# A change to a kernel

A Trainium2 kernel in raw Bass. Each change is traced through the code before it is run; then its result is given, and at the end why.

## The inputs

The reference program's inputs, by name, type and shape:

~~~text
L0_attn_x: float32 [2, 2048, 256]
L0_attn_qkv_w: float32 [256, 768]
L0_attn_qkv_b: float32 [768]
L0_attn_out_w: float32 [256, 256]
L0_attn_out_b: float32 [256]
L0_ffn_g1: float32 [256]
L0_ffn_be1: float32 [256]
L0_ffn_mix_w: float32 [256, 256]
L0_ffn_mix_b: float32 [256]
L0_ffn_g2: float32 [256]
L0_ffn_be2: float32 [256]
L0_ffn_router_w: float32 [256, 8]
L0_ffn_w1: float32 [8, 256, 1024]
L0_ffn_b1: float32 [8, 1024]
L0_ffn_w2: float32 [8, 1024, 256]
L0_ffn_b2: float32 [8, 256]
~~~

## The kernel

This version passes the check below. Parts that the changes do not touch are left out, as marked.

~~~python
import concourse.bass as bass
from concourse import mybir
from contextlib import ExitStack
F32 = mybir.dt.float32
BF16 = mybir.dt.bfloat16
I32 = mybir.dt.int32
U32 = mybir.dt.uint32
ALU = mybir.AluOpType
ACT = mybir.ActivationFunctionType
AX = mybir.AxisListType
B, S, D = 2, 2048, 256
H, HD = 16, 16
E, F = 8, 1024
P = 128
BH = B * H
T = B * S
NT = T // P
KT = S // P
QC = S // 512
KC = D // P
GT = 4
GROUPS = NT // GT
PARTS = 3
# ... lines 24 to 26 left out
ROWS_M = ROWS + PARTS
EPS = 1e-5
GAP = 110.0
REGION = T + P
ROW = D + 2
TILES = 72
class Mem:
    def __init__(self, nc, stack):
        self.nc, self.stack = nc, stack
    def sb(self, name, shape, dtype):
        return self.stack.enter_context(self.nc.sbuf_tensor(name, shape, dtype))
    def ps(self, name, shape, dtype=F32):
        return self.stack.enter_context(self.nc.psum_tensor(name, shape, dtype))
    def sem(self, name):
        return self.stack.enter_context(self.nc.semaphore(name))
class Chain:
    def __init__(self, engine, sem, base=0):
        self.engine, self.sem, self.base, self.n = engine, sem, base, 0
    def then(self, instruction):
# ... lines 46 to 79 stand in the diff
                    nc.gpsimd.memset(tile[:, :], 0.0).then_inc(filled, 1)
                pool.wait_ge(filled, 2)
                for tile in (keep["identity"], keep["identity16"]):
                    nc.gpsimd.affine_select(out=tile[:, :], in_=tile[:, :], compare_op=ALU.not_equal, fill=1.0,
                                            base=0, pattern=[[-1, P]], channel_multiplier=1)
def project(nc, dram, keep, hi_all, squares, key_sum):
    with ExitStack() as stack:
        m = Mem(nc, stack)
        raw = m.sb("qkv_raw", [P, KC + 1, H * 3 * HD], F32)
        trig = m.sb("trig", [P, 2, H, HD // 2], F32)
        rot_a = m.sb("rot_a", [P, KC + 1, H, HD // 2], F32)
# ... lines 91 to 94 left out
        x_in = m.sb("x_in", [P, 2, GT, D], F32)
        xT = m.sb("xT", [P, 2, KC, 512], F32)
        lower = m.sb("qk_lower", [P, 4, PARTS - 1, 512], BF16)
        rest = m.sb("qk_rest", [P, 4, 512], F32)
        p_x = [m.ps(f"p_x{i}", [P, 512]) for i in range(KC)]
        p_qk = [m.ps(f"p_qk{i}", [P, 512]) for i in range(4)]
        p_v = [m.ps(f"p_v{i}", [P, 2, D]) for i in range(2)]
        loaded_w = m.sem("pj_loaded_w")
        loaded_x = [m.sem(f"pj_loaded_x{i}") for i in range(2)]
# ... lines 104 to 107 left out
        x_turned = m.sem("pj_x_turned")
        xT_ready = [m.sem(f"pj_xT_ready{i}") for i in range(KC)]
# ... lines 110 to 116 left out
        stored = [m.sem(f"pj_stored{i}") for i in range(4)]
        x_rows = dram["x"].rearrange("b s c -> (b s) c")
        identity, v_all = keep["identity"], keep["v_all"]
        with nc.Block() as block:
            def store_parts(sp, b, c):
                for ft in range(4):
# ... lines 123 to 125 left out
                    sp.dma_start(dram["qk"][ft // 2][0, rows, cols], hi_all[:, ft, bass.ds(b * S + c * 512, 512)]
                                 ).then_inc(stored[ft], 16)
                    sp.dma_start(dram["qk"][ft // 2][1:, rows, cols].rearrange("t r n -> r t n"), lower[:, ft, :, :]
                                 ).then_inc(stored[ft], 16)
            @block.sync
            def _(sp):
                sp.dma_start(raw[:, 0:KC, :], dram["qkv_w"].rearrange("(s p) n -> p s n", p=P)).then_inc(loaded_w, 16)
                sp.dma_start(raw[:, KC, :], dram["qkv_b"].partition_broadcast(P)).then_inc(loaded_w, 16)
                sp.dma_start(trig[:, :, :, :].rearrange("p t h j -> p (t h j)"),
                             dram["trig"].partition_broadcast(P)).then_inc(loaded_w, 16)
                sp.sem_inc(x_turned, 4)
                for i in range(4):
                    sp.sem_inc(stored[i], 32)
                with sp.Fori(0, B) as b:
                    for c in range(QC):
                        g = b * QC + c
                        sp.wait_ge(x_turned, b * (2 * QC) + 2 * c + 2)
                        sp.dma_start(x_in[:, c % 2, :, :],
                                     x_rows[bass.ds(g * 512, 512), :].rearrange("(a p) n -> p a n", p=P)
                                     ).then_inc(loaded_x[c % 2], 16)
# ... lines 146 to 149 left out
                for i in range(4):
                    sp.wait_ge(stored[i], 32 * (GROUPS + 1))
            @block.vector
            def _(dve):
# ... lines 154 to 176 left out
                dve.sem_inc(rest_ready, 4)
                dve.sem_inc(xT_ready[1], 1)
                dve.sem_inc(v_ready, 2)
                with dve.Fori(0, B) as b:
                    for c in range(QC):
                        g = b * QC + c
                        dve.wait_ge(x_turned, b * (2 * QC) + 2 * c + 2 + 4)
                        nc.vector.tensor_copy(xT[:, c % 2, 1, :], p_x[1][:, :]).then_inc(xT_ready[1], 1)
# ... lines 185 to 200 left out
            def _(act):
                act.sem_inc(xT_ready[0], 1)
                act.wait_ge(bias_ready, 1)
                with act.Fori(0, B) as b:
                    for c in range(QC):
                        act.wait_ge(x_turned, b * (2 * QC) + 2 * c + 1 + 4)
                        nc.scalar.activation(xT[:, c % 2, 0, :], p_x[0][:, :], ACT.Identity
                                             ).then_inc(xT_ready[0], 1)
                        for ft in range(5):
# ... lines 210 to 216 left out
                            if ft > 0:
                                at = b * (4 * QC) + 4 * c + ft - 1
                                act.wait_ge(rest_ready, at + 1 + 4)
                                act.wait_ge(stored[ft - 1], b * (32 * QC) + 32 * c + 32)
# ... lines 221 to 223 left out
            def _(pool):
                pool.sem_inc(lo_ready, 4)
                with pool.Fori(0, B) as b:
                    for c in range(QC):
                        for ft in range(4):
                            pool.wait_ge(mid_ready, b * (4 * QC) + 4 * c + ft + 1)
                            nc.gpsimd.tensor_tensor(lower[:, ft, 1, :], rest[:, ft, :], lower[:, ft, 0, :],
                                                    ALU.subtract).then_inc(lo_ready, 1)
                            hi = hi_all[:, ft, bass.ds(b * S + c * 512, 512)]
                            nc.gpsimd.tensor_tensor(squares[:, ft, bass.ds(b * S + c * 512, 512)], hi, hi, ALU.mult)
            @block.tensor
            def _(pe):
# ... lines 236 to 240 left out
                with pe.Fori(0, B) as b:
                    for c in range(QC):
                        pe.wait_ge(loaded_x[c % 2], b * (8 * QC) + 16 * (c // 2 + 1))
                        for kc in range(KC):
                            pe.wait_ge(xT_ready[kc], b * QC + c + 1)
# ... lines 246 to 248 left out
                            last.then_inc(x_turned, 1)
                        for kc in range(KC):
                            pe.wait_ge(xT_ready[kc], b * QC + c + 2)
# ... lines 252 to 265 left out
def load_head(engine, dram, bh, q_rows, k_rows, loaded):
    for n, (part_q, part_k) in enumerate(zip(Q_ORDER, K_ORDER)):
        rows = slice(n * HD, (n + 1) * HD)
        engine.dma_start(q_rows[rows, :], dram["qk"][0][part_q, bass.ds(bh * HD, HD), :]).then_inc(loaded, 16)
        engine.dma_start(k_rows[rows, :], dram["qk"][1][part_k, bass.ds(bh * HD, HD), :]).then_inc(loaded, 16)
def maxima(nc, dram, keep):
    with ExitStack() as stack:
# ... lines 273 to 280 left out
        turned = m.sb("mx_turned", [PARTS * KT, P], BF16)
        p_s = [m.ps(f"mx_s{i}", [P, S]) for i in range(2)]
        loaded = m.sem("mx_loaded")
        scored = m.sem("mx_scored")
        reduced = m.sem("mx_reduced")
        split = m.sem("mx_split")
# ... lines 287 to 289 left out
        stored = m.sem("mx_stored")
        p_turn = p_s[0][:, 0:P // 2].bitcast(BF16)
        with nc.Block() as block:
            @block.sync
            def _(sp):
                wide = sp.value_load(keep["wide"][0:1, 0:1], min_val=0, max_val=P)
                with sp.If(wide > 0):
                    sp.sem_inc(stored, 16)
                    sp.sem_inc(parts_turned, 1)
                    with sp.Fori(0, BH) as bh:
                        sp.wait_ge(parts_turned, bh + 1)
                        load_head(sp, dram, bh, q_rows, k_rows, loaded)
                        sp.wait_ge(row_ready, bh + 1)
                        sp.dma_start(dram["negmax"][bass.ds(bh, 1), :, :].rearrange("o t (a n) -> (o t a) n", n=P),
                                     turned[:, :]).then_inc(stored, 16)
                    sp.wait_ge(stored, 16 * (BH + 1))
            @block.tensor
            def _(pe):
                wide = pe.value_load(keep["wide"][0:1, 0:1], min_val=0, max_val=P)
                with pe.If(wide > 0):
                    with pe.Fori(0, BH) as bh:
                        pe.wait_ge(loaded, (bh + 1) * (16 * 12))
                        for qt in range(KT):
                            if qt >= 2:
                                pe.wait_ge(reduced, bh * KT + qt - 1)
                            for c in range(QC):
                                last = nc.tensor.matmul(p_s[qt % 2][:, c * 512:(c + 1) * 512],
                                                        q_rows[0:ROWS, qt * P:(qt + 1) * P],
                                                        k_rows[0:ROWS, c * 512:(c + 1) * 512], start=True, stop=True)
                            last.then_inc(scored, 1)
                        pe.wait_ge(parts_ready, bh + 1)
                        nc.tensor.transpose(p_turn, columns[:, :],
                                            keep["identity16"][:, :]).then_inc(parts_turned, 1)
                        pe.wait_ge(row_ready, bh + 1)
            @block.vector
            def _(dve):
                wide = dve.value_load(keep["wide"][0:1, 0:1], min_val=0, max_val=P)
                with dve.If(wide > 0):
                    nc.vector.memset(columns[:, :], 0.0)
                    with dve.Fori(0, BH) as bh:
                        steps = Chain(dve, split, bh * 4)
                        for qt in range(KT):
                            dve.wait_ge(scored, bh * KT + qt + 1)
                            nc.vector.tensor_reduce(negmax[:, qt:qt + 1], p_s[qt % 2][:, :], AX.X, ALU.max, negate=True
                                                    ).then_inc(reduced, 1)
                        dve.wait_ge(reduced, bh * KT + KT)
                        dve.wait_ge(parts_turned, bh + 1)
                        steps.then(nc.vector.tensor_copy(parts[:, 0, :], negmax[:, :]))
                        steps.then(nc.vector.tensor_tensor(rest1[:, :], negmax[:, :], parts[:, 0, :], ALU.subtract))
                        steps.then(nc.vector.tensor_copy(parts[:, 1, :], rest1[:, :]))
                        steps.then(nc.vector.tensor_tensor(rest2[:, :], rest1[:, :], parts[:, 1, :], ALU.subtract))
                        nc.vector.tensor_copy(parts[:, 2, :], rest2[:, :]).then_inc(parts_ready, 1)
                        dve.wait_ge(parts_turned, bh + 2)
                        dve.wait_ge(stored, bh * 16 + 16)
                        nc.vector.tensor_copy(turned[:, :], p_turn[0:PARTS * KT, :]).then_inc(row_ready, 1)
def bounds(nc, dram, keep, hi_all, squares, key_sum):
    with ExitStack() as stack:
# ... lines 347 to 357 left out
        ones = m.sb("bd_ones", [P, P], BF16)
        p_q = m.ps("bd_pq", [P, S])
        p_k = m.ps("bd_pk", [P, S])
        filled = m.sem("bd_filled")
        selected = m.sem("bd_selected")
        zeroed = m.sem("bd_zeroed")
        step = m.sem("bd_step")
# ... lines 365 to 373 left out
        stored = m.sem("bd_stored")
        with nc.Block() as block:
            @block.gpsimd
            def _(pool):
                nc.gpsimd.memset(select[:, :, :], 1.0).then_inc(filled, 1)
                for kc in range(KC):
                    pool.wait_ge(filled, 2 * kc + 1)
                    nc.gpsimd.affine_select(out=select[:, kc, :], in_=select[:, kc, :], compare_op=ALU.is_ge,
                                            fill=0.0, base=P * kc, pattern=[[-HD, 32]], channel_multiplier=1
                                            ).then_inc(filled, 1)
                    pool.wait_ge(filled, 2 * kc + 2)
                    nc.gpsimd.affine_select(out=select[:, kc, :], in_=select[:, kc, :], compare_op=ALU.is_ge,
                                            fill=0.0, base=HD - 1 - P * kc, pattern=[[HD, 32]],
                                            channel_multiplier=-1).then_inc(filled, 1)
                pool.wait_ge(filled, 5)
                pool.sem_inc(selected, 1)
            @block.sync
            def _(sp):
                sp.wait_ge(zeroed, 1)
                sp.dma_start(dram["negmax"][:, 1:, :].rearrange("h t n -> h (t n)"), zeros[:, :]).then_inc(stored, 16)
                sp.wait_ge(mid_ready, 1)
                for b in range(B):
                    sp.dma_start(dram["negmax"][b * H:(b + 1) * H, 0, :], negmid[32 * b:32 * b + H, :]
                                 ).then_inc(stored, 16)
                sp.wait_ge(stored, 16 * (1 + B))
            @block.tensor
            def _(pe):
# ... lines 401 to 418 left out
                nc.tensor.matmul(p_q[:, 0:1], ones[:, :], narrow[:, :], start=True, stop=True).then_inc(counted, 1)
            @block.scalar
            def _(act):
                act.wait_ge(longest_ready, 1)
                act.wait_ge(q_normed, B)
                nc.scalar.activation(bound[:, :], p_q[0:R, :], ACT.Sqrt, scale=longest[:, 0:1]
                                     ).then_inc(bound_ready, 1)
            @block.vector
            def _(dve):
                v = nc.vector
                steps = Chain(dve, step)
                v.memset(zeros[:, :].bitcast(U32), 0).then_inc(zeroed, 1)
# ... lines 431 to 458 left out
    for _ in range(4):
# ... lines 460 to 466 left out
        last = dve.bn_stats(w["stats"][:, a, :], inp[:, a, :])
# ... lines 468 to 478 left out
        last = dve.tensor_scalar(out[:, a, :], inp[:, a, :], w["rstd"][:, a:a + 1], w["shift"][:, a:a + 1],
                                 ALU.mult, ALU.add)
# ... lines 481 to 487 left out
def attend_and_route(nc, dram, keep):
# ... lines 489 to 493 left out
    RING = 4
# ... lines 495 to 497 left out
    with ExitStack() as stack:
# ... lines 499 to 516 left out
        x_in = m.sb("rt_x_in", [P, GT, D], F32)
# ... lines 518 to 522 left out
        turned = m.sb("rt_turned", [P, KC, 512], F32)
# ... lines 524 to 540 left out
        ones = m.sb("rt_ones", [P, P], BF16)
# ... lines 542 to 546 left out
        scratch = {"iota_e": iota_e, "iota_t": m.sb("rt_iota_t", [P, TILES], F32),
                   "tiles_i": m.sb("rt_tiles_i", [P, E], I32), "last": m.sb("rt_last", [P, 1], F32),
                   "tile": m.sb("rt_tile", [P, TILES], F32), "row": m.sb("rt_row", [P, TILES], F32),
                   "passed": m.sb("rt_passed", [P, TILES, E], F32)}
# ... lines 551 to 553 left out
        ones_ready = m.sem("at_ones_ready")
# ... lines 555 to 558 left out
        weighed = m.sem("at_weighed")
        o_copied = m.sem("at_o_copied")
        rden_ready = m.sem("at_rden_ready")
        small_done = m.sem("at_small_done")
# ... lines 563 to 568 stand in the diff
        x_biased = m.sem("rt_x_biased")
        norm1_ready = m.sem("rt_norm1_ready")
        total_ready = m.sem("rt_total_ready")
        x2_ready = m.sem("rt_x2_ready")
# ... lines 573 to 594 left out
        with nc.Block() as block:
            @block.sync
            def _(sp):
# ... lines 598 to 602 left out
                def load_q(b, c, q, unit):
                    u = q % 2
                    sp.wait_ge(scored, unit * NG + NG)
                    cols = bass.ds(c * 512, 512)
# ... lines 607 to 613 left out
                def load_x(i):
                    sp.wait_ge(x_biased, i + 1)
                    sp.dma_start(x_in[:, :, :], x_rows[bass.ds(i * 512, 512), :].rearrange("(a p) n -> p a n", p=P)
                                 ).then_inc(loaded_x, 16)
                sp.sem_inc(scored, 2 * NG)
                load_k(0, 0)
                load_q(0, 0, 0, 0)
                sp.wait_ge(ones_ready, 1)
# ... lines 622 to 627 left out
                for dst, src in ((out_w, "out_w"), (mix_w, "mix_w"), (router_w, "router_w")):
                    sp.dma_start(dst[:, :, :], dram[src].rearrange("(s p) n -> p s n", p=P)).then_inc(loaded_w, 16)
                for name in rows:
                    sp.dma_start(rows[name][:, :], dram[name].partition_broadcast(P)).then_inc(loaded_w, 16)
# ... lines 632 to 637 stand in the diff
                    load_x(c)
                for q in range(UNITS):
                    sp.wait_ge(scored, 2 * NG + (QC - 1) * NB + (q + 1) * NG)
                    load_k(1, q)
                    load_q(1, 0, q, QC * UNITS + q)
                load_x(QC)
                with sp.Fori(1, QC) as c:
                    for q in range(UNITS):
                        load_q(1, c, q, (c + QC) * UNITS + q)
                    load_x(c + QC)
# ... lines 648 to 658 stand in the diff
                    end = sp.value_load(keep["ends"][0:1, e:e + 1], min_val=0, max_val=E * REGION - P)
                    sp.dma_start(dram["rows_in"][bass.ds(end, P), 0:D], zero_rows[:, :]).then_inc(padded, 16)
# ... lines 661 to 666 stand in the diff
                    pool.wait_ge(weighed, unit * NG + NG)
                    nc.gpsimd.tensor_copy(v_one[heads[1] % 2][:, :, :, 0:HD],
                                          v_all[:, bass.ds(heads[0] * H + heads[1] * QUAD, QUAD), :, :]
                                          ).then_inc(v_copied, 1)
                def route(i, q):
                    if q == 0:
                        pool.wait_ge(loaded_x, i * 16 + 16)
                        pool.wait_ge(kept_stored, i * 16 + 16)
                        nc.gpsimd.tensor_tensor(total[:, :, :], x_in[:, :, :], spread("out_b"), ALU.add
# ... lines 676 to 689 left out
                    if q == 3:
# ... lines 691 to 699 left out
                        pool.sem_inc(sent, 1)
                g = nc.gpsimd
                g.memset(ones[:, :], 1.0).then_inc(constants_ready, 1)
                pool.wait_ge(constants_ready, 1)
                g.affine_select(out=lower[:, :], in_=ones[:, :], compare_op=ALU.is_gt, fill=0.0, base=0,
                                pattern=[[1, P]], channel_multiplier=-1).then_inc(constants_ready, 1)
# ... lines 706 to 717 left out
                pool.sem_inc(weighed, 2 * NG)
# ... lines 719 to 723 left out
                pool.sem_inc(kept, 1)
                pool.sem_inc(sent, 1)
                pool.sem_inc(x_biased, 1)
                pool.sem_inc(kept_stored, 16)
# ... lines 728 to 738 left out
            def _(act):
                def exponentials(i, routed):
                    for n in range(NB):
                        width = 512 * len(chunks(n % NG))
                        act.wait_ge(scored, i * NB + n + 1 + 2 * NG)
                        act.wait_ge(weighed, i * NB + n + 1 - RING + 2 * NG)
# ... lines 745 to 764 left out
            def _(pe):
# ... lines 766 to 794 left out
                def turn(src, kc, job):
# ... lines 796 to 863 left out
                pe.sem_inc(o_copied, 1)
                pe.sem_inc(small_read, 1)
                pe.wait_ge(ones_ready, 1)
# ... lines 867 to 879 left out
            def _(dve):
# ... lines 881 to 887 left out
                def head_output(i, q, job):
# ... lines 889 to 899 left out
                    dve.sem_inc(small_read, 1)
                def route(i, q, steps, job):
                    def turned_half(kc):
                        job.arrived()
                        v.tensor_copy(turned[:, kc, :], small[:, :]).then_inc(small_read, 1)
# ... lines 905 to 922 left out
                    if q == 1:
# ... lines 924 to 928 left out
                        dve.sem_inc(x2_ready, 1)
# ... lines 930 to 935 left out
                    if q == 2:
# ... lines 937 to 943 left out
                        dve.sem_inc(shifted, 1)
                        dve.sem_inc(small_read, 1)
# ... lines 946 to 970 left out
                    if q == 3:
# ... lines 972 to 976 left out
                        dve.sem_inc(small_read, 1)
# ... lines 978 to 985 left out
                v.memset(k_rows[ROWS:ROWS_M, 0:QUAD, :], 1.0).then_inc(ones_ready, 1)
                dve.wait_ge(constants_ready, 8)
                v.tensor_scalar(carry[:, :], iota_e[:, :], float(REGION), None, ALU.mult).then_inc(carry_ready, 1)
                dve.wait_ge(carry_ready, 1)
                dve.sem_inc(doubled, 1)
# ... lines 991 to 1009 left out
def plan(nc, dve, carry, keep, scratch, made, mapped):
    v = nc.vector
    steps = Chain(dve, made)
    iota_e, iota_t = scratch["iota_e"], scratch["iota_t"]
    count, tiles_i, tiles, cum, cum2, last, tile = (scratch[n] for n in (
        "count", "tiles_i", "tiles", "cum", "cum2", "last", "tile"))
    passed, row = scratch["passed"], scratch["row"]
    steps.then(v.tensor_copy(keep["ends"][:, :], carry[:, :]))
    steps.then(v.scalar_tensor_tensor(count[:, :], iota_e[:, :], -float(REGION), carry[:, :], ALU.mult, ALU.add))
# ... lines 1019 to 1028 left out
    steps.then(v.tensor_tensor(passed[:, :, :], cum[:, :].unsqueeze(1).broadcast_to([P, TILES, E]),
                               tile[:, :].unsqueeze(2).broadcast_to([P, TILES, E]), ALU.is_le))
    steps.then(v.tensor_reduce(row[:, :], passed[:, :, :], AX.X, ALU.add))
    steps.then(v.tensor_copy(keep["tile_expert"][:, :], row[:, :]))
    steps.then(v.tensor_scalar(count[:, :], tiles[:, :], -float(P), float(REGION), ALU.mult, ALU.add))
    steps.then(v.tensor_tensor(passed[:, :, :], passed[:, :, :],
                               count[:, :].unsqueeze(1).broadcast_to([P, TILES, E]), ALU.mult))
    steps.then(v.tensor_reduce(row[:, :], passed[:, :, :], AX.X, ALU.add))
    steps.then(v.scalar_tensor_tensor(row[:, :], tile[:, :], float(P), row[:, :], ALU.mult, ALU.add))
# ... lines 1038 to 1071 stand in the diff
        y_seen = m.sem("ex_y_seen")
        identity, w1, w2 = keep["identity"], keep["w1"], keep["w2"]
# ... lines 1074 to 1099 stand in the diff
                        nc.gpsimd.indirect_dma_start(
                            out=dram["rows_out"], in_=y[:, r % 2, :], in_offset=None,
                            out_offset=bass.IndirectOffsetOnAxis(ap=x_in[:, r, D:D + 1].bitcast(U32), axis=0)
                        ).then_inc(scattered, 16)
                        pool.wait_ge(scattered, i * 16 + 16)
                        pool.wait_ge(y_seen, i + 1)
                        nc.gpsimd.tensor_tensor(spare[:, 1:2], y[:, r % 2, 0:1], y[:, r % 2, 1:2], ALU.add
# ... lines 1107 to 1141 stand in the diff
                for r in range(RING):
                    tile(TILES // RING - 1, r, True)
            @block.tensor
            def _(pe):
                def turn_x(turn, r, i, first=False):
                    pe.wait_ge(loaded_x[r], turn * 16 + 16)
                    if not first:
                        pe.wait_ge(xT_ready, i)
                    for kc in range(KC):
# ... lines 1151 to 1203 stand in the diff
                for r in range(RING):
                    tile(TILES // RING - 1, r, True)
def combine(nc, dram, keep):
    with ExitStack() as stack:
# ... lines 1208 to 1213 left out
        loaded = [m.sem(f"cb_loaded{u}") for u in range(2)]
        halved = m.sem("cb_halved")
        added = m.sem("cb_added")
        step = m.sem("cb_step")
        normed = m.sem("cb_normed")
        stored = [m.sem(f"cb_stored{u}") for u in range(2)]
        STEPS = LN_STEPS
        out_rows = dram["out"].rearrange("b s c -> (b s) c")
        with nc.Block() as block:
            @block.sync
            def _(sp):
                sp.sem_inc(added, 2)
                with sp.Fori(0, GROUPS // 2) as pair:
                    for u in range(2):
                        g = pair * 2 + u
                        sp.wait_ge(added, g + 1)
                        for n, src in enumerate((dram["kept"][bass.ds(g * 512, 512), :],
                                                 dram["rows_out"][bass.ds(g * 512, 512), :],
                                                 dram["rows_out"][bass.ds(g * 512 + T, 512), :])):
                            sp.dma_start(got[:, u, n, :, :], src.rearrange("(a p) n -> p a n", p=P)
                                         ).then_inc(loaded[u], 16)
            @block.gpsimd
            def _(pool):
                with pool.Fori(0, GROUPS // 2) as pair:
                    for u in range(2):
                        pool.wait_ge(added, pair * 2 + u + 1)
                        pool.wait_ge(loaded[u], pair * 48 + 48)
                        nc.gpsimd.tensor_tensor(half[:, u, :, :], got[:, u, 0, :, :], got[:, u, 1, :, :], ALU.add
                                                ).then_inc(halved, 1)
            @block.vector
            def _(dve):
                v = nc.vector
                with dve.Fori(0, GROUPS // 2) as pair:
                    for u in range(2):
                        g = pair * 2 + u
                        steps = Chain(dve, step, g * STEPS)
                        dve.wait_ge(halved, g + 1)
                        v.tensor_tensor(total[:, :, :], half[:, u, :, :], got[:, u, 2, :, :], ALU.add
                                        ).then_inc(added, 1)
                        dve.wait_ge(added, g + 3)
                        dve.wait_ge(stored[u], pair * 16 + 16)
                        layer_norm(v, steps, out[:, u, :, :], total, w)
                        assert steps.n == STEPS, steps.n
            @block.scalar
            def _(act):
                for u in range(2):
                    act.sem_inc(stored[u], 16)
                with act.Fori(0, GROUPS // 2) as pair:
                    for u in range(2):
                        g = pair * 2 + u
                        act.wait_ge(step, (g + 1) * STEPS)
                        act.dma_start(out_rows[bass.ds(g * 512, 512), :].rearrange("(a p) n -> p a n", p=P),
                                      out[:, u, :, :]).then_inc(stored[u], 16)
                for u in range(2):
                    act.wait_ge(stored[u], 16 * (GROUPS // 2 + 1))
def program(nc, dram):
    with ExitStack() as stack:
        m = Mem(nc, stack)
        keep = {
            "identity": m.sb("identity", [P, P], F32),
            "identity16": m.sb("identity16", [P, P], BF16),
            "ends": m.sb("ends", [P, E], I32),
            "tile_expert": m.sb("tile_expert", [P, TILES], I32),
# ... lines 1277 to 1290 stand in the diff
            squares = keep["w1_place"][:, 2 * T:4 * T].bitcast(BF16).rearrange("p (k n) -> p k n", k=4)
            key_sum = f.sb("key_sum", [P, KC, GROUPS], F32)
            project(nc, dram, keep, hi_all, squares, key_sum)
            bounds(nc, dram, keep, hi_all, squares, key_sum)
# ... lines 1295 to 1298 left out
_NAMES = {'x': 'L0_attn_x', 'qkv_w': 'L0_attn_qkv_w', 'qkv_b': 'L0_attn_qkv_b', 'out_w': 'L0_attn_out_w',
          'out_b': 'L0_attn_out_b', 'g1': 'L0_ffn_g1', 'be1': 'L0_ffn_be1', 'mix_w': 'L0_ffn_mix_w',
          'mix_b': 'L0_ffn_mix_b', 'g2': 'L0_ffn_g2', 'be2': 'L0_ffn_be2', 'router_w': 'L0_ffn_router_w',
          'w1': 'L0_ffn_w1', 'b1': 'L0_ffn_b1', 'w2': 'L0_ffn_w2', 'b2': 'L0_ffn_b2'}
# ... lines 1303 to 1307 left out
def kernel(**inputs):
# ... lines 1309 to 1313 left out
    arrays, dram = {}, {}
    for short, name in _NAMES.items():
        arrays["in_" + short] = _np.ascontiguousarray(inputs[name])
    arrays["in_trig"] = _trig_table()
    for name, a in arrays.items():
        dram[name[3:]] = nc.dram_tensor(name, a.shape, _mybir.dt.from_np(a.dtype), kind="ExternalInput").ap()
# ... lines 1320 to 1326 stand in the diff
    program(nc, dram)
    r = _run(nc, [arrays], core_ids=[0])
    return r.results[0]["out_0"]
~~~

## The check

Each version is built for the chip and then run in the instruction-level simulator with its race detector on. The run must end, and the outputs must be finite and agree with the reference within bounds. A version can fail by a data race, a semaphore race, a deadlock, NaN or inf, wrong values, a read of memory that it has not written, or a refusal by the build. The simulator fills memory that was never written with NaN and refuses most reads of bytes that still belong to an earlier tile.

## Change 1, to the kernel above

~~~diff
--- before.py
+++ after.py
@@ -46,34 +46,11 @@
         instruction.then_inc(self.sem, 1)
         self.n += 1
         self.engine.wait_ge(self.sem, self.base + self.n)
-def constants(nc, dram, keep):
+def constants(nc, keep):
     with ExitStack() as stack:
         m = Mem(nc, stack)
-        b_in = m.sb("co_b_in", [E, F + D], F32)
-        b_rest = m.sb("co_b_rest", [E, F + D], F32)
-        b_parts = m.sb("co_b_parts", [E, PARTS, F + D], BF16)
         filled = m.sem("co_filled")
-        loaded = m.sem("co_loaded")
-        step = m.sem("co_step")
-        split = m.sem("co_split")
-        stored = m.sem("co_stored")
         with nc.Block() as block:
-            @block.sync
-            def _(sp):
-                sp.dma_start(b_in[:, 0:F], dram["b1"]).then_inc(loaded, 16)
-                sp.dma_start(b_in[:, F:], dram["b2"]).then_inc(loaded, 16)
-                sp.wait_ge(split, 1)
-                sp.dma_start(dram["b_parts"].rearrange("t e n -> e t n"), b_parts[:, :, :]).then_inc(stored, 16)
-                sp.wait_ge(stored, 16)
-            @block.vector
-            def _(dve):
-                v = nc.vector
-                steps = Chain(dve, step)
-                dve.wait_ge(loaded, 32)
-                steps.then(v.tensor_copy(b_parts[:, 0, :], b_in[:, :]))
-                steps.then(v.tensor_tensor(b_rest[:, :], b_in[:, :], b_parts[:, 0, :], ALU.subtract))
-                steps.then(v.tensor_copy(b_parts[:, 1, :], b_rest[:, :]))
-                v.tensor_tensor(b_parts[:, 2, :], b_rest[:, :], b_parts[:, 1, :], ALU.subtract).then_inc(split, 1)
             @block.gpsimd
             def _(pool):
                 for tile in (keep["identity"], keep["identity16"]):
@@ -563,6 +540,7 @@
         small_read = m.sem("at_small_read")
         loaded_w = m.sem("rt_loaded_w")
         loaded_x = m.sem("rt_loaded_x")
+        loaded_b = m.sem("rt_loaded_b")
         constants_ready = m.sem("rt_constants_ready")
         carry_ready = m.sem("rt_carry_ready")
         step = m.sem("rt_step")
@@ -632,6 +610,8 @@
                 for q in range(2, UNITS):
                     load_q(0, 0, q, q)
                 load_x(0)
+                sp.dma_start(keep["b1"][:, :, :], dram["b1"].rearrange("e (c p) -> p e c", p=P)
+                             ).then_inc(loaded_b, 16)
                 with sp.Fori(1, QC) as c:
                     for q in range(UNITS):
                         load_q(0, c, q, c * UNITS + q)
@@ -648,11 +628,11 @@
                 sp.wait_ge(scored, GROUPS * NB + 2 * NG)
                 for e in range(E):
                     sp.dma_start(keep["w1"][:, e, :, :], dram["w1"][e].rearrange("(s p) n -> p s n", p=P)
-                                 ).then_inc(keep["loaded_experts"], 16)
+                                 ).then_inc(keep["loaded_w1"], 16)
                 sp.wait_ge(weighed, GROUPS * NB + 2 * NG)
                 for e in range(E):
                     sp.dma_start(keep["w2"][:, e, :, :], dram["w2"][e].rearrange("(s p) n -> p s n", p=P)
-                                 ).then_inc(keep["loaded_experts"], 16)
+                                 ).then_inc(keep["loaded_w2"], 16)
                 sp.wait_ge(mapped, 1)
                 sp.wait_ge(sent, GROUPS + 1)
                 for e in range(E):
@@ -661,6 +641,7 @@
                     sp.dma_start(dram["rows_in"][bass.ds(end, P), D:ROW], pad_home[:, e, :].bitcast(F32)
                                  ).then_inc(padded, 16)
                 sp.wait_ge(padded, 32 * E)
+                sp.wait_ge(loaded_b, 16)
             @block.gpsimd
             def _(pool):
                 def copy_v(unit, heads):
@@ -1038,34 +1019,30 @@
     v.tensor_copy(keep["tile_row"][:, :], row[:, :]).then_inc(mapped, 1)
 def experts(nc, dram, keep):
     FC = F // P
-    RING = 4
+    RING = 6
     with ExitStack() as stack:
         m = Mem(nc, stack)
-        b1_rows = m.sb("ex_b1_rows", [P, E, F], BF16)
-        b2_rows = m.sb("ex_b2_rows", [P, E, D], BF16)
-        ones = m.sb("ex_ones", [P, P], BF16)
         x_in = m.sb("ex_x_in", [P, RING, ROW], F32)
         xT = m.sb("ex_xT", [P, 2, KC, P], F32)
-        h = m.sb("ex_h", [P, 2, F], F32)
-        hT = m.sb("ex_hT", [P, FC, P], F32)
+        w1_now = m.sb("ex_w1_now", [P, 2, KC, F], F32)
+        b1_now = m.sb("ex_b1_now", [P, RING, FC], F32)
+        hT = m.sb("ex_hT", [P, 2, FC, P], F32)
         y = m.sb("ex_y", [P, 2, D], F32)
+        b2 = m.sb("ex_b2", [P, E, D], F32)
         spare = m.sb("ex_spare", [P, 2], F32)
         p_x = m.ps("ex_px", [P, KC, P])
-        p_h = [m.ps(f"ex_ph{u}", [P, F]) for u in range(2)]
-        p_t = m.ps("ex_pt", [P, FC, P])
-        p_y = m.ps("ex_py", [P, D])
-        zeroed = m.sem("ex_zeroed")
-        ones_ready = m.sem("ex_ones_ready")
-        b_placed = m.sem("ex_b_placed")
+        p_h = [m.ps(f"ex_ph{u}", [P, FC, P]) for u in range(2)]
+        p_y = [m.ps(f"ex_py{u}", [P, 512]) for u in range(2)]
         loaded_x = [m.sem(f"ex_loaded_x{r}") for r in range(RING)]
+        loaded_b2 = m.sem("ex_loaded_b2")
         x_turned = m.sem("ex_x_turned")
         xT_ready = m.sem("ex_xT_ready")
+        w1_ready = m.sem("ex_w1_ready")
+        b1_ready = m.sem("ex_b1_ready")
         hidden = m.sem("ex_hidden")
         h_ready = m.sem("ex_h_ready")
-        h_turned = m.sem("ex_h_turned")
-        hT_a = m.sem("ex_hT_a")
-        hT_d = m.sem("ex_hT_d")
         y_done = m.sem("ex_y_done")
+        y_sum = m.sem("ex_y_sum")
         y_ready = m.sem("ex_y_ready")
         scattered = m.sem("ex_scattered")
         y_free = m.sem("ex_y_free")
@@ -1074,26 +1051,24 @@
         with nc.Block() as block:
             @block.sync
             def _(sp):
-                sp.wait_ge(zeroed, 2)
-                for t in range(PARTS):
-                    sp.dma_start(b1_rows[t:t + 1, :, :], dram["b_parts"][t:t + 1, :, 0:F]).then_inc(b_placed, 16)
-                    sp.dma_start(b2_rows[t:t + 1, :, :], dram["b_parts"][t:t + 1, :, F:]).then_inc(b_placed, 16)
-                with sp.Fori(0, TILES // RING) as turn:
+                def load(turn, r):
+                    i = turn * RING + r
+                    row = sp.value_load(keep["tile_row"][0:1, bass.ds(i, 1)], min_val=0, max_val=E * REGION - P)
+                    sp.wait_ge(y_free, i + 1)
+                    sp.dma_start(x_in[:, r, :], dram["rows_in"][bass.ds(row, P), :]).then_inc(loaded_x[r], 16)
+                for r in range(RING):
+                    load(0, r)
+                sp.dma_start(b2[:, :, :], dram["b2"].partition_broadcast(P)).then_inc(loaded_b2, 16)
+                with sp.Fori(1, TILES // RING) as turn:
                     for r in range(RING):
-                        i = turn * RING + r
-                        row = sp.value_load(keep["tile_row"][0:1, bass.ds(i, 1)], min_val=0,
-                                            max_val=E * REGION - P)
-                        sp.wait_ge(y_free, i + 1)
-                        sp.dma_start(x_in[:, r, :], dram["rows_in"][bass.ds(row, P), :]).then_inc(loaded_x[r], 16)
+                        load(turn, r)
             @block.gpsimd
             def _(pool):
                 pool.sem_inc(y_free, RING)
-                nc.gpsimd.memset(b2_rows[:, :, :], 0.0).then_inc(zeroed, 1)
-                nc.gpsimd.memset(b1_rows[:, :, :], 0.0).then_inc(zeroed, 1)
                 with pool.Fori(0, TILES // RING) as turn:
                     for r in range(RING):
                         i = turn * RING + r
-                        pool.wait_ge(y_ready, i + 2)
+                        pool.wait_ge(y_ready, i + 3)
                         pool.wait_ge(y_free, i + RING)
                         nc.gpsimd.tensor_tensor(spare[:, 0:1], y[:, r % 2, 0:1], y[:, r % 2, 1:2], ALU.add
                                                 ).then_inc(y_seen, 1)
@@ -1107,35 +1082,49 @@
                                                 ).then_inc(y_free, 1)
             @block.scalar
             def _(act):
-                act.sem_inc(hT_a, 1)
-                with act.Fori(0, TILES // 2) as pair:
-                    for u in range(2):
-                        act.wait_ge(hidden, pair * 2 + u + 1)
-                        act.wait_ge(h_turned, pair * 2 + u + 1)
-                        nc.scalar.activation(h[:, u, :], p_h[u][:, :], ACT.Silu).then_inc(h_ready, 1)
-                        act.wait_ge(h_turned, pair * 2 + u + 3)
-                        nc.scalar.activation(hT[:, 0:FC // 2, :], p_t[:, 0:FC // 2, :], ACT.Identity
-                                             ).then_inc(hT_a, 1)
+                act.sem_inc(h_ready, 4)
+                with act.Fori(0, TILES // RING) as turn:
+                    for r in range(RING):
+                        i, u = turn * RING + r, r % 2
+                        act.wait_ge(y_done, i + 1)
+                        act.wait_ge(b1_ready, i + 1)
+                        for fc in range(FC):
+                            act.wait_ge(hidden, i * 2 + 1 + fc // (FC // 2))
+                            last = nc.scalar.activation(hT[:, u, fc, :], p_h[u][:, fc, :], ACT.Silu,
+                                                        bias=b1_now[:, r, fc:fc + 1])
+                            if fc % (FC // 2) == FC // 2 - 1:
+                                last.then_inc(h_ready, 1)
             @block.vector
             def _(dve):
                 v = nc.vector
-                v.memset(ones[:, :], 1.0).then_inc(ones_ready, 1)
-                dve.sem_inc(hT_d, 1)
-                dve.sem_inc(y_ready, 1)
-                for u in range(2):
-                    dve.wait_ge(x_turned, u + 1)
-                    v.tensor_copy(xT[:, u, :, :], p_x[:, :, :]).then_inc(xT_ready, 1)
+                def fetch(turn, r, i):
+                    e = dve.value_load(keep["tile_expert"][0:1, bass.ds(i, 1)], min_val=0, max_val=E - 1)
+                    dve.wait_ge(x_turned, i + 1)
+                    v.tensor_copy(xT[:, r % 2, :, :], p_x[:, :, :]).then_inc(xT_ready, 1)
+                    v.tensor_copy(b1_now[:, r, :], keep["b1"][:, bass.ds(e, 1), :].rearrange("p o c -> p (o c)")
+                                  ).then_inc(b1_ready, 1)
+                    v.tensor_copy(w1_now[:, r % 2, :, :], w1[:, bass.ds(e, 1), :, :]
+                                  .rearrange("p o s n -> p (o s) n")).then_inc(w1_ready, 1)
+                dve.sem_inc(y_ready, 2)
+                dve.wait_ge(keep["loaded_w1"], 16 * E)
+                fetch(None, 0, 0)
+                fetch(None, 1, 1)
+                dve.wait_ge(hidden, 2)
+                fetch(None, 2, 2)
                 def tile(turn, r, is_last):
                     i, u = turn * RING + r, r % 2
-                    dve.wait_ge(h_turned, i + 3)
-                    v.tensor_copy(hT[:, FC // 2:, :], p_t[:, FC // 2:, :]).then_inc(hT_d, 1)
-                    dve.wait_ge(y_done, i + 1)
+                    if not (is_last and r >= RING - 3):
+                        dve.wait_ge(hidden, i * 2 + 4)
+                        fetch(turn, (r + 3) % RING, i + 3)
+                    e = dve.value_load(keep["tile_expert"][0:1, bass.ds(i, 1)], min_val=0, max_val=E - 1)
+                    dve.wait_ge(y_done, i + 3)
                     dve.wait_ge(y_free, i + RING - 1)
-                    v.tensor_scalar(y[:, u, :], p_y[:, :], x_in[:, r, D + 1:D + 2], None, ALU.mult
+                    v.tensor_tensor(y[:, u, :], p_y[u][:, 0:D], b2[:, bass.ds(e, 1), :]
+                                    .rearrange("p o n -> p (o n)"), ALU.add).then_inc(y_sum, 1)
+                    dve.wait_ge(y_sum, i + 1)
+                    v.tensor_scalar(y[:, u, :], y[:, u, :], x_in[:, r, D + 1:D + 2], None, ALU.mult
                                     ).then_inc(y_ready, 1)
-                    if not (is_last and r >= RING - 2):
-                        dve.wait_ge(x_turned, i + 3)
-                        v.tensor_copy(xT[:, u, :, :], p_x[:, :, :]).then_inc(xT_ready, 1)
+                dve.wait_ge(loaded_b2, 16)
                 with dve.Fori(0, TILES // RING - 1) as turn:
                     for r in range(RING):
                         tile(turn, r, False)
@@ -1151,53 +1140,37 @@
                         last = nc.tensor.transpose(p_x[:, kc, :], x_in[:, r, kc * P:(kc + 1) * P], identity[:, :])
                     last.then_inc(x_turned, 1)
                 def hide(u, i):
+                    pe.wait_ge(xT_ready, i + 1)
+                    pe.wait_ge(w1_ready, i + 1)
+                    pe.wait_ge(h_ready, i * 2 + 2)
+                    for fc in range(FC):
+                        for kc in range(KC):
+                            last = nc.tensor.matmul(p_h[u][:, fc, :], w1_now[:, u, kc, fc * P:(fc + 1) * P],
+                                                    xT[:, u, kc, :], start=(kc == 0), stop=(kc == KC - 1))
+                        if fc % (FC // 2) == FC // 2 - 1:
+                            last.then_inc(hidden, 1)
+                def reduce(u, i):
                     e = pe.value_load(keep["tile_expert"][0:1, bass.ds(i, 1)], min_val=0, max_val=E - 1)
-                    pe.wait_ge(xT_ready, i + 1)
-                    for c in range(F // 512):
-                        cut = slice(c * 512, (c + 1) * 512)
-                        nc.tensor.matmul(p_h[u][:, cut], ones[:, :],
-                                         b1_rows[:, bass.ds(e, 1), cut].rearrange("p o n -> p (o n)"),
-                                         start=True, stop=False)
-                        for kc in range(KC):
-                            last = nc.tensor.matmul(p_h[u][:, cut], xT[:, u, kc, :],
-                                                    w1[:, bass.ds(e, 1), kc, cut].rearrange("p o n -> p (o n)"),
-                                                    start=False, stop=(kc == KC - 1))
-                    last.then_inc(hidden, 1)
-                def turn_h(u, i):
-                    pe.wait_ge(h_ready, i + 1)
-                    pe.wait_ge(hT_a, i + 1)
-                    pe.wait_ge(hT_d, i + 1)
+                    pe.wait_ge(y_ready, i + 1)
                     for fc in range(FC):
-                        last = nc.tensor.transpose(p_t[:, fc, :], h[:, u, fc * P:(fc + 1) * P], identity[:, :])
-                    last.then_inc(h_turned, 1)
-                def reduce(i):
-                    e = pe.value_load(keep["tile_expert"][0:1, bass.ds(i, 1)], min_val=0, max_val=E - 1)
-                    pe.wait_ge(hT_a, i + 2)
-                    pe.wait_ge(hT_d, i + 2)
-                    pe.wait_ge(y_ready, i + 1)
-                    nc.tensor.matmul(p_y[:, :], ones[:, :],
-                                     b2_rows[:, bass.ds(e, 1), :].rearrange("p o n -> p (o n)"),
-                                     start=True, stop=False)
-                    for fc in range(FC):
-                        last = nc.tensor.matmul(p_y[:, :], hT[:, fc, :],
+                        pe.wait_ge(h_ready, i * 2 + 5 + fc // (FC // 2))
+                        last = nc.tensor.matmul(p_y[u][:, 0:D], hT[:, u, fc, :],
                                                 w2[:, bass.ds(e, 1), fc, :].rearrange("p o n -> p (o n)"),
-                                                start=False, stop=(fc == FC - 1))
+                                                start=(fc == 0), stop=(fc == FC - 1))
                     last.then_inc(y_done, 1)
                 def tile(turn, r, is_last):
                     i, u = turn * RING + r, r % 2
-                    turn_h(u, i)
                     if not (is_last and r == RING - 1):
                         hide(1 - u, i + 1)
-                    reduce(i)
-                    if not (is_last and r >= RING - 2):
-                        turn_x(turn + (r + 2) // RING, (r + 2) % RING, i + 2)
-                pe.sem_inc(h_turned, 2)
-                pe.wait_ge(ones_ready, 1)
+                    if not (is_last and r >= RING - 3):
+                        turn_x(turn + (r + 3) // RING, (r + 3) % RING, i + 3)
+                    reduce(u, i)
+                pe.sem_inc(y_done, 2)
                 turn_x(0, 0, 0, first=True)
                 turn_x(0, 1, 1)
-                pe.wait_ge(b_placed, 16 * 2 * PARTS)
-                pe.wait_ge(keep["loaded_experts"], 16 * 2 * E)
                 hide(0, 0)
+                turn_x(0, 2, 2)
+                pe.wait_ge(keep["loaded_w2"], 16 * E)
                 with pe.Fori(0, TILES // RING - 1) as turn:
                     for r in range(RING):
                         tile(turn, r, False)
@@ -1277,14 +1250,16 @@
             "tile_row": m.sb("tile_row", [P, TILES], I32),
             "wide": m.sb("wide", [P, 1], I32),
             "wide_ready": m.sem("wide_ready"),
-            "loaded_experts": m.sem("loaded_experts"),
+            "loaded_w1": m.sem("loaded_w1"),
+            "loaded_w2": m.sem("loaded_w2"),
+            "b1": m.sb("b1_turned", [P, E, F // P], F32),
             "w1_place": m.sb("w1_place", [P, E * KC * F], F32),
             "w2_place": m.sb("w2_place", [P, E * F // P * D], F32),
         }
         keep["w1"] = keep["w1_place"][:, :].rearrange("p (e s n) -> p e s n", e=E, s=KC)
         keep["w2"] = keep["w2_place"][:, :].rearrange("p (e s n) -> p e s n", e=E, s=F // P)
         keep["v_all"] = keep["w2_place"][:, 0:BH * KT * HD].rearrange("p (h a w) -> p h a w", h=BH, a=KT)
-        constants(nc, dram, keep)
+        constants(nc, keep)
         with ExitStack() as first:
             f = Mem(nc, first)
             hi_all = keep["w1_place"][:, 0:2 * T].bitcast(BF16).rearrange("p (k n) -> p k n", k=4)
@@ -1320,7 +1295,6 @@
     dram["out"] = nc.dram_tensor("out_0", (B, S, D), F32, kind="ExternalOutput").ap()
     dram["qk"] = [nc.dram_tensor(f"{n}_parts", (PARTS, BH * HD, S), BF16, kind="Internal").ap() for n in "qk"]
     dram["negmax"] = nc.dram_tensor("negmax", (BH, PARTS, S), BF16, kind="Internal").ap()
-    dram["b_parts"] = nc.dram_tensor("b_parts", (PARTS, E, F + D), BF16, kind="Internal").ap()
     dram["rows_in"] = nc.dram_tensor("rows_in", (E * REGION, ROW), F32, kind="Internal").ap()
     dram["rows_out"] = nc.dram_tensor("rows_out", (2 * T + E * P, D), F32, kind="Internal").ap()
     dram["kept"] = nc.dram_tensor("kept", (T, D), F32, kind="Internal").ap()
~~~

### Trace

1. The hunks, in order.
 - `constants` loses its sync and vector blocks, five buffers and semaphores, and the `dram` argument.
 - `attend_and_route` gains semaphore `loaded_b`, one DMA of `b1` into `keep["b1"]`, and a final `sp.wait_ge(loaded_b, 16)`. `loaded_experts` splits into `loaded_w1` and `loaded_w2`.
 - `experts`: RING goes from 4 to 6. The new buffers are `w1_now`, `b1_now`, `b2` and a double `hT`. PSUM holds `p_x`, two `p_h` and two `p_y`. All five engine programs are rewritten, with new counts.
 - `program` adds `b1_turned` and two semaphores. `kernel` drops the DRAM tensor `b_parts`.

2. Constants. Do any waits remain on the removed `loaded`, `step`, `split` or `stored`? The gpsimd body uses only `filled`. The only printed readers of `b_parts`, the two loads in `experts`, go too. The single call is now `constants(nc, keep)`.

3. The `b1` load. The destination is [128, 8, 8]. The source `"e (c p) -> p e c"` has steps 1, 1024 and 128, and e and c fold to step 128, count 64. That makes 8192 four-byte runs, 512 per engine over 16 engines, far under 65,535. The Trainium skill's DMA page says a strided last dim becomes one descriptor per element: slow, but legal. Whether the builder wants a permission for it is not visible, since lines 1309 to 1313 are left out. Every byte of `keep["b1"]` is written, and `sp.wait_ge(loaded_b, 16)` holds sync in that block until it lands, before `experts` runs.

4. Space. The experts buffers come to 6192 + 2048 + 16384 + 192 + 8192 + 2048 + 8192 + 8 = 43,256 bytes. The kept tiles are 131,072 for w1/w2 plus about 1.6 KiB. The total is about 176,000, well below 208 KiB. The attention phase grows by 256 bytes; its full total cannot be formed.

5. PSUM. Do the `p_h` halves sit on bank edges? `p_x` is 1 KiB and comes first. The old `p_h[u][:, cut]` matmuls wrote 512 fp32 columns each, one full bank, after the same 1 KiB `p_x`, so allocation must round to banks. New banks: 1 + 2 + 2 + 1 + 1 = 7 of 8. `fc` 0 to 3 fill the first bank of `p_h[u]`, 4 to 7 the second. Each `fc` group opens with `start=(kc == 0)` and finishes before the next opens. Clearing bits does not touch finished data, so four groups per bank are sound.

6. ScalarE against TensorE on `p_h`. `act.wait_ge(hidden, i * 2 + 1 + fc // (FC // 2))` takes the first bank after the first increment, while the PE writes the second. Reuse: hide(i) waits `h_ready >= i*2+2`. With 4 preset, tile i-2 complete gives 4 + 2(i-1) = 2i+2. For i=0 it needs 2, for i=2 it needs 6, for i=71 it needs 144; tile 69 complete gives 144. No bank is shared in time.

7. `hT`. ScalarE waits `y_done >= i+1`; with 2 preset, reduce(i-2) brings it to i+1. The PE waits `h_ready >= i*2+5+fc//4`, which the first half of tile i brings to 2i+5 and the second to 2i+6. One increment stands for four activations; the skill's ScalarE queue is strict FIFO and engine-attached increments fire on completion. The half count holds.

8. `xT`, `w1_now`, `b1_now`. Is fetch(i+3) too early for two slots? It overwrites what hide(i+1) read, and `dve.wait_ge(hidden, i * 2 + 4)` means hide(i+1) finished. In the prologue fetch 0 and 1 take empty slots, and fetch 2 follows `hidden >= 2`, meaning hide(0). `b1_now` has six slots, so fetch(i+3) overwrites tile i-3's bias. hide(i+1) itself waited for ScalarE's tile i-1, which is later than i-3. Three loads behind, the slots are free. Readers: hide waits `xT_ready` and `w1_ready` at i+1, ScalarE waits `b1_ready` at i+1.

9. `p_x`. turn_x(i) waits `xT_ready >= i`, which is copy i-1 finished; fetch waits `x_turned >= i+1`. One bank alternates strictly.

10. `w1` and `w2`. The DVE reads `w1` only after `keep["loaded_w1"]` reaches 128, the sum of eight DMAs; the PE reads `w2` after `loaded_w2` does. `b2` is loaded whole, and `dve.wait_ge(loaded_b2, 16)` precedes the first addition.

11. `y` and `p_y`. The DVE waits `y_done >= i+3`, reduce(i) finished. `y_free >= i+RING-1` is i+5, and pool tile i-2 gives 6+(i-1) = i+5. The add takes one PSUM and one SBUF input, legal on VectorE. `y_sum >= i+1` orders the in-place multiply. `y_ready` then becomes i+3, which the pool waits for. reduce(i) waits `y_ready >= i+1`, tile i-2 consumed; neighbouring tiles use separate banks.

12. `x_in`. load(i) waits `y_free >= i+1`, i.e. pool tile i-6 after its scatter; that tile's transposes and DVE scaling precede its `y_ready`. The DVE's read of `x_in[:, r, D+1]` follows `x_turned`, so the load is ordered through the PE.

13. Cycles. Start: turn_x 0, turn_x 1 (copy 0), hide 0, turn_x 2 (copy 1). Fetch 2 needs hide 0 and turn_x 2. Tile 0: hide 1 needs fetch 1 and `h_ready >= 4`, the preset. turn_x 3 needs copy 2. The DVE's tile 0 needs hidden 4 and x_turned 4, both before reduce 0, which needs ScalarE on hidden 1 and 2. Middle, i=30: hide 31 needs fetch 31 from DVE tile 28; turn_x 33 needs copy 32 from tile 29 and load 33, which needs pool tile 27. All point backwards. End: turn 11, r=2 is i=68, which fetches and turns 71; r=3 to 5 skip. hide(71) runs at i=70 and r=5 skips it. 12 × 6 = 72.

14. Operands and arithmetic. `lhsT = w1_now[..., fc*P:...]` has K over D and M over F, `rhs` is `xT`, so `p_h` holds hᵀ with F on partitions. The bias [P,1] is `b1[e, fc*128+p]`, matching the rearrangement. Reduce contracts `hT` chunk fc with `w2[:, e, fc, :]`, the same `(s p)` order as the load. `b2` is added before the gate multiply, as in the old matmul. Shapes in fetch: [128,2,1024] and [128,8] on both sides. The expert register keeps the bound E-1 used by the PE.

15. Weighing. No race, cycle or stale read was found. What remains open is a build refusal: the element-wise `b1` DMA, or the unseen attention-phase total. The riskiest new access is the DVE overwriting `w1_now` while the PE reads it; `dve.wait_ge(hidden, i * 2 + 4)` closes it. The forecast is a pass.

Verdict before the run: it passes the check (chance of passing: 84 in 100).

### Result

The version was refused by the build.

~~~text
ValueError: Your last dimension for in_b1 ap.ap=[[1, 128], [128, 64]] isn't contiguous! This results in O(n) DMAs for 1 element each. Fix or silence with `dma_start(..., allow_slow_non_contiguous=True)` or `with nc.allow_non_contiguous_dma(reason=...)`, which add [1, 1] padding
  line 1301, in kernel: program(nc, dram)
  line 1271, in program: attend_and_route(nc, dram, keep)
  line 574, in attend_and_route: @block.sync
  line 613, in _: sp.dma_start(keep["b1"][:, :, :], dram["b1"].rearrange("e (c p) -> p e c", p=P)
~~~

## Trying a fix

Step 3 already found this fault: it read the folded source as step 128, count 64, which is the message's `[128, 64]` behind `[1, 128]`, and left the builder's permission open. The repair needs contiguous 128-element rows and an on-chip transpose; `constants` already makes `identity`, so it goes there.

~~~diff
--- before.py
+++ after.py
@@ -47,9 +47,30 @@
         self.n += 1
         self.engine.wait_ge(self.sem, self.base + self.n)
-def constants(nc, keep):
+def constants(nc, dram, keep):
     with ExitStack() as stack:
         m = Mem(nc, stack)
+        used = E * F // P
+        b_rows = m.sb("co_b_rows", [P, P], F32)
+        p_b = m.ps("co_pb", [P, P])
         filled = m.sem("co_filled")
+        loaded = m.sem("co_loaded")
+        zeroed = m.sem("co_zeroed")
+        turned = m.sem("co_turned")
         with nc.Block() as block:
+            @block.sync
+            def _(sp):
+                sp.dma_start(b_rows[0:used, :], dram["b1"].rearrange("e (c p) -> (e c) p", p=P)).then_inc(loaded, 16)
+                sp.wait_ge(loaded, 16)
+            @block.tensor
+            def _(pe):
+                pe.wait_ge(loaded, 16)
+                pe.wait_ge(zeroed, 1)
+                pe.wait_ge(filled, 4)
+                nc.tensor.transpose(p_b[:, :], b_rows[:, :], keep["identity"][:, :]).then_inc(turned, 1)
+            @block.vector
+            def _(dve):
+                nc.vector.memset(b_rows[used:P, :], 0.0).then_inc(zeroed, 1)
+                dve.wait_ge(turned, 1)
+                nc.vector.tensor_copy(keep["b1"][:, :, :].rearrange("p e c -> p (e c)"), p_b[:, 0:used])
             @block.gpsimd
             def _(pool):
@@ -59,5 +80,5 @@
                 for tile in (keep["identity"], keep["identity16"]):
                     nc.gpsimd.affine_select(out=tile[:, :], in_=tile[:, :], compare_op=ALU.not_equal, fill=1.0,
-                                            base=0, pattern=[[-1, P]], channel_multiplier=1)
+                                            base=0, pattern=[[-1, P]], channel_multiplier=1).then_inc(filled, 1)
 def project(nc, dram, keep, hi_all, squares, key_sum):
     with ExitStack() as stack:
@@ -541,5 +562,4 @@
         loaded_w = m.sem("rt_loaded_w")
         loaded_x = m.sem("rt_loaded_x")
-        loaded_b = m.sem("rt_loaded_b")
         constants_ready = m.sem("rt_constants_ready")
         carry_ready = m.sem("rt_carry_ready")
@@ -611,6 +631,4 @@
                     load_q(0, 0, q, q)
                 load_x(0)
-                sp.dma_start(keep["b1"][:, :, :], dram["b1"].rearrange("e (c p) -> p e c", p=P)
-                             ).then_inc(loaded_b, 16)
                 with sp.Fori(1, QC) as c:
                     for q in range(UNITS):
@@ -642,5 +660,4 @@
                                  ).then_inc(padded, 16)
                 sp.wait_ge(padded, 32 * E)
-                sp.wait_ge(loaded_b, 16)
             @block.gpsimd
             def _(pool):
@@ -1260,5 +1277,5 @@
         keep["w2"] = keep["w2_place"][:, :].rearrange("p (e s n) -> p e s n", e=E, s=F // P)
         keep["v_all"] = keep["w2_place"][:, 0:BH * KT * HD].rearrange("p (h a w) -> p h a w", h=BH, a=KT)
-        constants(nc, keep)
+        constants(nc, dram, keep)
         with ExitStack() as first:
             f = Mem(nc, first)
~~~

The load now moves 64 contiguous rows of 128 elements. Row e*8+c becomes column e*8+c, so `keep["b1"]` keeps the layout the bias read expects. The transpose waits for the load, for the zeroed rows 64 to 127 and for `filled` at 4, both identities. The 512-byte buffer and one bank are released afterwards. The open risk is a fault in the rewritten `experts`, which the refusal came too early to test. Chance of passing: 80 in 100.

The patched version passed the check.

The run confirms that contiguous rows and a transpose pass the builder, and that the rewritten `experts` passes the check; it was not run on a chip. The patch cures the fault. Step 3 had found the strided pattern but called it legal, so it had not found the fault itself. The transpose is one repair and was not strictly needed: the message also offers a permission on the call or around it, which was not tried. The patch gives up loading `b1` beside the attention work, brings sync and vector work back into `constants`, and adds tensor work that it did not have before. The printed code shows no second such load. The wait for `filled` at 4 and the zeroed rows were not tested alone.

## Why change 1 failed

The deciding rule is the builder's own, stated in its message: in raw Bass, as here, a DMA source whose last dimension is not contiguous is refused unless the call or an enclosing context permits it. The Trainium skill's DMA page gives the ground, that such a last dimension lowers to one descriptor per element. Before the change, `sp.dma_start(b_in[:, 0:F], dram["b1"])` read whole rows and kept F innermost.

On a chip. The build refuses this version, so no program exists and nothing reaches a chip.

The trace in hindsight. Step 3 went wrong. It had the folded pattern, the 8192 four-byte runs and the page's rule on strided last dims, then concluded "slow, but legal". It left the builder's permission as "not visible" and went on. Legality was judged by the descriptor limit alone: 512 per engine against 65,535.

The printed code showed the departure. The neighbouring weight loads, such as `rearrange("(s p) n -> p s n", p=P)`, keep a contiguous n innermost; the new call carries no permission, and no printed line around it opens a context that grants one.

Step 15 listed the element-wise load as an open refusal but forecast a pass, so the real cause was named and underweighted.

Step 1 also miscounts: `constants` loses three buffers (`b_in`, `b_rest`, `b_parts`) and four semaphores (`loaded`, `step`, `split`, `stored`), seven in all and not five. The forecast does not rest on that number.

These later counts stand when redone: 43,256 bytes, seven banks, and the `h_ready`, `y_done`, `y_free` and `xT_ready` thresholds. The experts code they cover is unchanged in the patched version, which passed.

To carry over. When a change adds a DMA whose rearrangement or slice may leave a strided axis in the last place, fold the access pattern and look at the last dimension's step. If in raw Bass, as here, it is above 1 and no permission stands on the call or around it, expect this builder to refuse it, even where the descriptor count is under the limit.
